# A change to a kernel

A Trainium2 kernel in raw Bass. Each change is traced through the code before it is run; then its result is given, and at the end why.

## The inputs

From the reference program:

~~~python
kernel_name = 'mk_xattn_ffn_d1_seqx_r8_b7cc3f'
~~~

The reference program's inputs, by name, type and shape:

~~~text
x: float32 [64, 64, 128]
ctx_1024: float32 [64, 64, 128]
mask_1x1xSxS2_ik0: int32 [1, 1, 64, 64]
L0_xattn_Wq: float32 [128, 128]
L0_xattn_bq: float32 [128]
L0_xattn_Wk: float32 [128, 128]
L0_xattn_bk: float32 [128]
L0_xattn_Wv: float32 [128, 128]
L0_xattn_bv: float32 [128]
L0_xattn_Wo: float32 [128, 128]
L0_xattn_bo: float32 [128]
L0_ffn_Wr: float32 [128, 8]
L0_ffn_br: float32 [8]
L0_ffn_ln_g: float32 [128]
L0_ffn_ln_b: float32 [128]
L0_ffn_W1: float32 [8, 128, 512]
L0_ffn_b1: float32 [8, 512]
L0_ffn_W2: float32 [8, 512, 128]
L0_ffn_b2: float32 [8, 128]
~~~

## The kernel

This version passes the check below. Parts that the changes do not touch are left out, as marked.

~~~python
from contextlib import ExitStack
import numpy as np
import concourse.bass as bass
from concourse import mybir
F32, BF16, I32 = mybir.dt.float32, mybir.dt.bfloat16, mybir.dt.int32
ALU = mybir.AluOpType
ACT = mybir.ActivationFunctionType
AX = mybir.AxisListType
NB, S, D, H = 64, 64, 128, 16
DK = D // H
E, F = 8, 512
T = NB * S
P = 128
NP = T // P
FC = F // P
SLOTS = (T + E * (P - 1)) // P
ROWS = (E * T + SLOTS * P + P - 1) // P * P
DUMMY = T
EPS = 1e-5
MASKED = -1e9
WP = F + FC * D + FC + D
TB = T.bit_length() - 1
def at(h, u, k, n):
    turn, buf = h + (u + k) // n, (u + k) % n
    return n * turn + buf, turn, buf
def wait(eng, sem, value):
    if not (isinstance(value, int) and value <= 0):
        eng.wait_ge(sem, value)
def steps(eng, step, first, main, last, n):
    for j in range(first, n * main[0]):
        step(j // n, j % n)
    with eng.Fori(main[0], main[1]) as h:
        for u in range(n):
            step(h, u)
    for j in range(n * main[1], last):
        step(j // n, j % n)
def build(nc, x, ctxT, mask, wqT, bq, wkT, bk, wvT, bv, woT, bo, wr, br, ln_g, ln_b, wpk, out):
    rows = nc.dram_tensor("rows_dram", [T + P, 2 * D], F32).ap()
    table = nc.dram_tensor("table_dram", [ROWS, 2], I32).ap()
    with ExitStack() as ctx:
        def sb(name, shape, dt=F32):
            return ctx.enter_context(nc.sbuf_tensor(name, shape, dt))
        def sem(name):
            return ctx.enter_context(nc.semaphore(name))
# ... lines 45 to 51 left out
        ident = sb("ident", [P, P])
        eye2 = sb("eye2", [S, 2, S], BF16)
        before = sb("before", [P, P], BF16)
# ... lines 55 to 59 left out
        tokid = sb("tokid", [P, NP], I32)
        maski = sb("maski", [P, S], I32)
        maskf = sb("maskf", [P, S])
        rowany = sb("rowany", [P, 1])
        pen = sb("pen", [S, 4, S], BF16)
        tinit = sb("tinit", [P, ROWS // P, 2], I32)
        zrow = sb("zrow", [P, 2 * D])
        X = sb("X", [P, NP, D])
        C = sb("C", [P, 2, P])
        Cv = sb("Cv", [P, 2, P])
# ... lines 70 to 74 left out
        GT = sb("GT", [P, 2, 3, P])
        QT = sb("QT", [P, 2, P])
        KT = sb("KT", [P, 2, P])
        Kb = sb("Kb", [P, 2, 4, P])
        VB = sb("VB", [P, 2, 2, H // 2, 2, DK + 1])
        Pr = sb("Pr", [P, 2, H * S])
        mx = sb("mx", [P, 2, H])
        PT = sb("PT", [P, 2, H * S])
        rsum = sb("rsum", [P, 2, H])
        On = sb("On", [P, 2, D])
        xb = sb("xb", [P, 2, D])
        row = sb("row", [P, 2, 2 * D])
        xt = sb("xt", [P, 2, D])
        st2 = sb("st2", [P, 2, 6])
        mv2 = sb("mv2", [P, 2, 2])
        ve2 = sb("ve2", [P, 2, 2])
        rs2 = sb("rs2", [P, 2, 2])
        half = sb("half", [P, 2])
        lg = sb("lg", [P, 2, E])
        lmx = sb("lmx", [P, 2, 1])
        lsub = sb("lsub", [P, 2, E])
        lex = sb("lex", [P, 2, E])
        lsum = sb("lsum", [P, 2, 1])
# ... lines 98 to 101 left out
        pt1 = sb("pt1", [P, 2, E])
        pt2 = sb("pt2", [P, 2, E])
        posf = sb("posf", [P, 2, 1])
        posi = sb("posi", [P, 2, 1], I32)
        ent = sb("ent", [P, 2, 2], I32)
        cnt = sb("cnt", [1, E])
        cnti = sb("cnti", [1, E], I32)
        blki = sb("blki", [1, E], I32)
# ... lines 110 to 113 left out
        se = sb("se", [1, SLOTS])
        sc_ = sb("sc_", [1, SLOTS])
        siota = sb("siota", [1, SLOTS])
        sr = sb("sr", [1, SLOTS])
        sr2 = sb("sr2", [1, SLOTS])
        slotf = sb("slotf", [1, 2, SLOTS])
        slot = sb("slot", [1, 2, SLOTS], I32)
        R, NW, LA = 8, 4, 8
        ENT = sb("ENT", [P, SLOTS, 2], I32)
        WR = sb("WR", [P, NW, WP])
        G = sb("G", [P, R, 2 * D])
        xg = sb("xg", [P, 2, P])
        hT = sb("hT", [P, 2, F])
        yb = sb("yb", [P, 2, D])
        ot = sb("ot", [P, R, D])
        ps = ctx.enter_context(nc.psum_tensor("ps", [P, 8, 512], F32))
        psG = ps[:, 6, 0:384].rearrange("p (a b) -> p a b", a=3)
        psQ, psK, psV = ps[:, 7, 0:128], ps[:, 7, 128:256], ps[:, 7, 256:384]
        psPV, psO, psL, psR = ps[:, 6, 0:144], ps[:, 6, 144:272], ps[:, 6, 272:280], ps[:, 6, 280:288]
        psS = ps[:, 0:4, 0:256]
        s_w = [sem(f"w_in_{n}") for n in ("proj", "small", "mask")]
        s_const = sem("consts")
        s_bqs = sem("bqs_ready")
        s_pen = sem("penalty_ready")
        s_init = sem("tables_initialised")
        s_cdve = sem("dve_consts")
        x_in = [sem(f"x_in{u}") for u in range(2)]
        c_in = [sem(f"c_in{u}") for u in range(2)]
# ... lines 142 to 148 left out
        s_pv, s_nm, s_wo = sem("pv"), sem("normed"), sem("out_proj")
        s_x1, s_r2, s_xt2, s_lg = sem("residual_stats"), sem("ln2_rstd"), sem("ln2"), sem("logits")
        s_rt, s_ex, s_rk, s_pos = sem("routed"), sem("gate_sum"), sem("ranks"), sem("places")
        r_out = [sem(f"row_out{u}") for u in range(2)]
        e_out = [sem(f"entry_out{u}") for u in range(2)]
        s_tot, s_slot = sem("totals"), sem("slot_table")
        e_in = [sem(f"entries_in{u}") for u in range(R)]
        w_in = [sem(f"expert_in{u}") for u in range(NW)]
        g_in = [sem(f"rows_in{u}") for u in range(R)]
        o_out = [sem(f"result_out{u}") for u in range(R)]
        b_tx, b_xg, b_up = sem("b_transposed"), sem("b_xT"), sem("b_up")
        b_ra, b_rd = sem("b_relu_act"), sem("b_relu_dve")
        b_dn, b_y, b_o = sem("b_down"), sem("b_y"), sem("b_result")
        block = ctx.enter_context(nc.Block())
        A1 = NP + 5
        def pair(h, u, k):
            p = at(h, u, k, 2)
            return None if isinstance(h, int) and not 0 <= p[0] < NP else p
        def w1_of(s, c):
            return WR[:, s % NW, P * c:P * c + P]
        def w2_of(s, c):
            return WR[:, s % NW, F + D * c:F + D * c + D]
        def b1_of(s, c):
            return WR[:, s % NW, F + FC * D + c:F + FC * D + c + 1]
        def b2_of(s):
            return WR[:, s % NW, F + FC * D + FC:WP]
        def h_ps(s, c):
            return ps[:, 2 * (s % 2) + c // 2, P * (c % 2):P * (c % 2) + P]
        @block.sync
        def _(sp):
            def load(h, u):
                if (t := pair(h, u, 5)):
                    p, n, q = t
                    wait(sp, x_in[q], 16 * n)
                    sp.dma_start(X[:, bass.ds(p, 1), :], x[bass.ds(p * P, P), :].rearrange("t (o d) -> t o d", o=1)).then_inc(x_in[q], 16)
                if (t := pair(h, u, 4)):
                    p, n, q = t
                    wait(sp, s_pj, p - 1)
                    sp.dma_start(C[:, q, :], ctxT[:, bass.ds(p * P, P)]).then_inc(c_in[q], 16)
                if (t := pair(h, u, 2)):
                    p, n, q = t
                    wait(sp, s_pj, p + 1)
                    sp.dma_start(Cv[:, q, :], ctxT[:, bass.ds(p * P, P)]).then_inc(cv_in[q], 16)
            def step(h, u):
                load(h, u)
                if (t := pair(h, u, -4)):
                    p, n, q = t
                    sp.wait_ge(s_xt2, 2 * p + 2)
                    sp.dma_start(rows[bass.ds(p * P, P), :], row[:, q, :]).then_inc(r_out[q], 16)
            load(-3, 1)
            sp.dma_start(Wq[:], wqT).then_inc(s_w[0], 16)
            load(-2, 0)
            sp.dma_start(Wk[:], wkT).then_inc(s_w[0], 16)
            sp.dma_start(Wv[:], wvT).then_inc(s_w[0], 16)
            sp.dma_start(Wo[:], woT).then_inc(s_w[0], 16)
            load(-2, 1)
            load(-1, 0)
            load(-1, 1)
            for j in range(0, A1):
                step(j // 2, j % 2)
            sp.wait_ge(s_slot, 1)
            for q in range(2):
                sp.wait_ge(r_out[q], 16 * (NP // 2))
                sp.wait_ge(e_out[q], 16 * (NP // 2))
            def first_row(s):
                return sp.value_load(slot[0:1, 1, s:s + 1], min_val=0, max_val=ROWS - P)
            for s in range(SLOTS):
                for t in range(2 * s if s <= LA else s + LA, 2 * s + 2 if s < LA else s + LA + 1):
                    if t < SLOTS:
                        wait(sp, e_in[t % R], 16 * (t // R))
                        sp.dma_start(ENT[:, t:t + 1, :], table[bass.ds(first_row(t), P), :].rearrange("t (o d) -> t o d", o=1)).then_inc(e_in[t % R], 16)
                w = s % NW
                wait(sp, w_in[w], 16 * (s // NW))
                wait(sp, b_y, s - NW + 1)
                sp.dma_start(WR[:, w:w + 1, :], wpk[bass.ds((first_row(s) >> TB) & (E - 1), 1)].rearrange("o p n -> p o n")).then_inc(w_in[w], 16)
            for q in range(R):
                sp.wait_ge(o_out[q], 16 * len(range(q, SLOTS, R)))
        @block.gpsimd
        def _(pool):
            g = nc.gpsimd
            g.memset(ident[:], 0.0).then_inc(s_const, 1)
            g.memset(eye2[:], 0.0).then_inc(s_const, 1)
            g.memset(ones[:], 1.0).then_inc(s_const, 1)
            g.memset(hm16[:], 1.0).then_inc(s_const, 1)
            pool.wait_ge(s_const, 4)
            g.affine_select(out=ident[:], in_=ident[:], compare_op=ALU.not_equal, fill=1.0, base=0,
                            pattern=[[-1, P]], channel_multiplier=1).then_inc(s_const, 1)
            g.affine_select(out=eye2[:], in_=eye2[:], compare_op=ALU.not_equal, fill=1.0, base=0,
                            pattern=[[0, 2], [-1, S]], channel_multiplier=1).then_inc(s_const, 1)
# ... lines 238 to 246 left out
            g.iota(desc[:], pattern=[[-1, E]], base=E, channel_multiplier=0,
                   allow_small_or_imprecise_dtypes=True).then_inc(s_const, 1)
            g.iota(tokid[:], pattern=[[P, NP]], base=0, channel_multiplier=1).then_inc(s_const, 1)
            g.iota(sl[:], pattern=[[1, SLOTS], [0, E]], base=0, channel_multiplier=0,
                   allow_small_or_imprecise_dtypes=True).then_inc(s_const, 1)
            g.iota(siota[:], pattern=[[1, SLOTS]], base=0, channel_multiplier=0,
                   allow_small_or_imprecise_dtypes=True).then_inc(s_const, 1)
            g.memset(zrow[:], 0.0).then_inc(s_const, 1)
            g.iota(tinit[:], pattern=[[0, ROWS // P], [-DUMMY, 2]], base=DUMMY, channel_multiplier=0).then_inc(s_const, 1)
            pool.wait_ge(s_const, 16)
            pool.dma_start(table.rearrange("(p r) c -> p r c", p=P), tinit[:]).then_inc(s_init, 16)
            pool.dma_start(rows[T:T + P, :], zrow[:]).then_inc(s_init, 16)
            g.memset(half[:], -0.5).then_inc(s_const, 1)
            pool.wait_ge(s_const, 17)
            pool.wait_ge(s_cdve, 3)
            pool.wait_ge(s_bo, 2)
            last_entry, last_row, last_token = (g.to_reg(n) for n in (ROWS - 1, T + P - 1, T - 1))
            def settle(bound):
                g.reg_alu(bound, bound, (1 << 16) - 1, ALU.bitwise_and)
            def step(h, u):
                if (t := pair(h, u, 3)):
                    p, n, q = t
                    pool.wait_ge(s_ln1, 3 * p + 3)
                    wait(pool, s_xn, p - 1)
                    g.tensor_tensor(out=rs1[:, q, :], in0=ve1[:, q, :], in1=half[:, 0:1], op=ALU.pow).then_inc(s_r1, 1)
                if (t := pair(h, u, -2)):
                    p, n, q = t
                    pool.wait_ge(x_in[q], 16 * (n + 1))
                    wait(pool, s_x1, 5 * (p - 2) + 1)
                    g.tensor_tensor(out=xb[:, q:q + 1, :], in0=X[:, bass.ds(p, 1), :], in1=bo_e[:, None, :],
                                    op=ALU.add).then_inc(s_xb, 1)
                if (t := pair(h, u, -3)):
                    p, n, q = t
                    pool.wait_ge(s_x1, 5 * p + 5)
                    wait(pool, s_xt2, 2 * (p - 1))
                    g.tensor_tensor(out=rs2[:, q, :], in0=ve2[:, q, :], in1=half[:], op=ALU.pow).then_inc(s_r2, 1)
                if (t := pair(h, u, 2)):
                    p, n, q = t
                    pool.wait_ge(s_k, p + 1)
                    wait(pool, s_s, p - 1)
                    g.tensor_tensor(out=Kb[:, q, :, :], in0=KT[:, q:q + 1, :].to_broadcast([P, 4, P]),
                                    in1=hmask[:, :, None].to_broadcast([P, 4, P]), op=ALU.mult).then_inc(s_kb, 1)
                if (t := pair(h, u, -5)):
                    p, n, q = t
                    pool.wait_ge(s_pos, 6 * p + 6)
                    if isinstance(p, int) and p == 0:
                        pool.wait_ge(s_init, 32)
                    settle(last_entry)
                    g.indirect_dma_start(out=table, out_offset=bass.IndirectOffsetOnAxis(ap=posi[:, q, :], axis=0),
                                         in_=ent[:, q, :], in_offset=None, bounds_check=last_entry,
                                         oob_is_err=False).then_inc(e_out[q], 16)
            for j in range(-3, A1):
                step(j // 2, j % 2)
            for s in range(-4, SLOTS + 1):
                if s + 4 < SLOTS:
                    t = s + 4
                    q = t % R
                    pool.wait_ge(e_in[q], 16 * (t // R + 1))
                    wait(pool, b_o, t - R + 1)
                    settle(last_row)
                    g.indirect_dma_start(out=G[:, q, :], out_offset=None, in_=rows,
                                         in_offset=bass.IndirectOffsetOnAxis(ap=ENT[:, t, 0:1], axis=0),
                                         bounds_check=last_row, oob_is_err=False).then_inc(g_in[q], 16)
                if s >= 1:
                    t = s - 1
                    q = t % R
                    pool.wait_ge(b_o, t + 1)
                    settle(last_token)
                    g.indirect_dma_start(out=out, out_offset=bass.IndirectOffsetOnAxis(ap=ENT[:, t, 0:1], axis=0),
                                         in_=ot[:, q, :], in_offset=None, bounds_check=last_token,
                                         oob_is_err=False).then_inc(o_out[q], 16)
        @block.scalar
        def _(act):
            a = nc.scalar
            act.dma_start(maski[0:S, :], mask).then_inc(s_w[2], 16)
            act.dma_start(maski[S:P, :], mask).then_inc(s_w[2], 16)
            for n, v in enumerate((bq, bk, ln_g, ln_b, bv)):
                act.dma_start(cols[:, n:n + 1], v.rearrange("(d o) -> d o", o=1)).then_inc(s_w[1], 16)
            act.dma_start(bo_r[:], bo.rearrange("(o d) -> o d", o=1).to_broadcast([P, D])).then_inc(s_w[1], 16)
            act.dma_start(br_r[:], br.rearrange("(o d) -> o d", o=1).to_broadcast([P, E])).then_inc(s_w[1], 16)
# ... lines 327 to 333 left out
            def step(h, u):
                i = 2 * h + u
                def probs_copy(m):
                    if (t := pair(h, u, -1)):
                        p, n, q = t
                        if m == 0:
                            wait(act, s_pv, p - 1)
                        act.wait_ge(s_x, 2 * p + m + 1)
                        a.activation(PT[:, q, 512 * m:512 * m + 512], ps[:, 4 + m, :], ACT.Copy).then_inc(s_pt, 1)
                probs_copy(0)
                there = [k for k, d in enumerate((2, -3, -4)) if pair(h, u, d)]
                if there:
                    lo, hi = there[0], there[-1] + 1
                    act.wait_ge(s_t, i + 3)
                    a.activation(GT[:, u, lo:hi, :], psG[:, lo:hi, :], ACT.Copy).then_inc(s_g, 1)
                probs_copy(1)
                if (t := pair(h, u, -5)):
                    p, n, q = t
                    act.wait_ge(s_rt, 7 * p + 3)
                    wait(act, s_pos, 6 * (p - 1))
                    a.activation(lex[:, q, :], lsub[:, q, :], ACT.Exp, accum_out=lsum[:, q, :]).then_inc(s_ex, 1)
                if (t := pair(h, u, 0)):
                    p, n, q = t
                    act.wait_ge(s_sm, 2 * p + 2)
                    a.activation(Pr[:, q, :], Pr[:, q, :], ACT.Exp, scale=rowany[:, 0:1]).then_inc(s_p, 1)
                if (t := pair(h, u, 2)):
                    p, n, q = t
                    act.wait_ge(s_pj, i + 3)
                    wait(act, s_s, p - 1)
                    a.activation(QT[:, q, :], psQ, ACT.Identity, bias=bqs[:, 0:1], scale=scale).then_inc(s_q, 1)
                    wait(act, s_kb, p - 1)
                    a.activation(KT[:, q, :], psK, ACT.Identity, bias=cols[:, 1:2]).then_inc(s_k, 1)
                if (t := pair(h, u, 0)):
                    p, n, q = t
                    act.wait_ge(s_pj, i + 3)
                    wait(act, s_pv, p - 1)
                    for h2 in range(2):
                        for b in range(2):
                            src = psV[64 * b:64 * b + 64, :].rearrange("k (j t d) -> k j t d", t=2, d=DK)
                            a.activation(VB[64 * h2:64 * h2 + 64, q, b, :, h2, 0:DK], src[:, :, h2, :],
                                         ACT.Copy).then_inc(s_v, 1)
            for j in range(-2, A1):
                step(j // 2, j % 2)
            for s in range(-1, SLOTS):
                if s + 1 < SLOTS:
                    t = s + 1
                    act.wait_ge(b_tx, t + 1)
                    wait(act, b_up, t - 1)
                    a.activation(xg[:, t % 2, :], ps[:, 4 + t % 2, 0:P], ACT.Identity,
                                 bias=cols[:, 3:4], scale=cols[:, 2:3]).then_inc(b_xg, 1)
                if s >= 0:
                    act.wait_ge(b_up, s + 1)
                    wait(act, b_dn, s - 1)
                    for c in range(2):
                        a.activation(hT[:, s % 2, P * c:P * c + P], h_ps(s, c), ACT.Relu,
                                     bias=b1_of(s, c)).then_inc(b_ra, 1)
        @block.vector
        def _(dve):
# ... lines 392 to 401 left out
            dve.wait_ge(s_w[2], 32)
            v.tensor_scalar(maskf[:], maski[:], 0, None, ALU.not_equal).then_inc(s_pen, 1)
            dve.wait_ge(s_pen, 1)
            v.tensor_reduce(out=rowany[:], in_=maskf[:], axis=AX.X, op=ALU.max).then_inc(s_pen, 1)
            v.tensor_scalar(pen[:], maskf[0:S, None, :].to_broadcast([S, 4, S]), -1.0, -MASKED, ALU.add, ALU.mult).then_inc(s_pen, 1)
            dve.wait_ge(s_const, 16)
            dve.wait_ge(s_w[1], 16 * 8)
            dve.wait_ge(s_bo, 1)
            v.tensor_tensor(out=bo_e[:], in0=bo_r[:], in1=psV[:, 0:D], op=ALU.add).then_inc(s_bo, 1)
            def step(h, u):
                new = pair(h, u, 3)
# ... lines 413 to 417 left out
                if (t := pair(h, u, 2)):
# ... lines 419 to 421 left out
                    v.tensor_scalar(xn[:, q:q + 1, :], X[:, bass.ds(p, 1), :], mv1[:, q, 0:1], rs1[:, q, :],
                                    ALU.subtract, ALU.mult).then_inc(s_xn, 1)
                if (t := pair(h, u, -4)):
                    p, n, q = t
                    dve.wait_ge(s_r2, p + 1)
                    wait(dve, s_t, p + 5)
                    v.tensor_scalar(xt[:, q, :], row[:, q, 0:D], mv2[:, q, 0:1], rs2[:, q, 0:1],
                                    ALU.subtract, ALU.mult).then_inc(s_xt2, 1)
                    v.tensor_scalar(row[:, q, D:2 * D], row[:, q, 0:D], mv2[:, q, 0:1], rs2[:, q, 1:2],
                                    ALU.subtract, ALU.mult).then_inc(s_xt2, 1)
                if new:
                    p, n, q = new
                    v.bn_aggr(out=mv1[:, q, :], in_=st1[:, q, :]).then_inc(s_ln1, 1)
                if (t := pair(h, u, -5)):
                    p, n, q = t
                    dve.wait_ge(s_rt, 7 * p + 1)
                    v.tensor_reduce(out=lmx[:, q, :], in_=lg[:, q, :], axis=AX.X, op=ALU.max).then_inc(s_rt, 1)
                    dve.wait_ge(s_rt, 7 * p + 2)
                    wait(dve, s_ex, p - 1)
# ... lines 441 to 479 left out
                if res:
                    p, n, q = res
                    dve.wait_ge(s_wo, p + 1)
                    dve.wait_ge(s_xb, p + 1)
                    wait(dve, r_out[q], 16 * n)
                    v.tensor_tensor(out=row[:, q, 0:D], in0=psO, in1=xb[:, q, :], op=ALU.add).then_inc(s_x1, 1)
                if (t := pair(h, u, -4)):
                    p, n, q = t
                    dve.wait_ge(s_lg, p + 1)
                    v.tensor_tensor(out=lg[:, q, :], in0=psL, in1=br_r[:], op=ALU.add).then_inc(s_rt, 1)
                if res:
                    p, n, q = res
                    dve.wait_ge(s_x1, 5 * p + 1)
                    v.bn_stats(out=st2[:, q, :], in_=row[:, q, 0:D]).then_inc(s_x1, 1)
                    dve.wait_ge(s_x1, 5 * p + 2)
                old = pair(h, u, -5)
                if old:
                    p, n, q = old
                    dve.wait_ge(s_rk, p + 1)
                    v.tensor_tensor(out=pt1[:, q, :], in0=psR, in1=eoff[:], op=ALU.add).then_inc(s_pos, 1)
                if res:
                    p, n, q = res
# ... lines 502 to 506 left out
                if res:
                    p, n, q = res
                    dve.wait_ge(s_x1, 5 * p + 3)
                    wait(dve, s_r2, p - 1)
                    v.tensor_scalar(ve2[:, q, 0:1], mv2[:, q, 1:2], EPS, None, ALU.add).then_inc(s_x1, 1)
                    v.tensor_scalar(ve2[:, q, 1:2], mv2[:, q, 1:2], 1 + EPS, EPS * EPS, ALU.mult, ALU.add).then_inc(s_x1, 1)
                if old:
                    p, n, q = old
                    dve.wait_ge(s_pos, 6 * p + 2)
                    v.tensor_reduce(out=posf[:, q, :], in_=pt2[:, q, :], axis=AX.X, op=ALU.add).then_inc(s_pos, 1)
                    wait(dve, e_out[q], 16 * n)
                    v.tensor_scalar(ent[:, q, 0:1], tokid[:, bass.ds(p, 1)], 0, None, ALU.add).then_inc(s_pos, 1)
                    dve.wait_ge(s_ex, p + 1)
                    v.reciprocal(ent[:, q, 1:2].bitcast(F32), lsum[:, q, :]).then_inc(s_pos, 1)
                    dve.wait_ge(s_pos, 6 * p + 3)
                    v.tensor_copy(posi[:, q, :], posf[:, q, :]).then_inc(s_pos, 1)
            for j in range(-3, A1):
                step(j // 2, j % 2)
            k = [0]
            s_tab = s_cdve
            base = 3
            def link(ins):
                k[0] += 1
                ins.then_inc(s_tab, 1)
                dve.wait_ge(s_tab, base + k[0])
# ... lines 532 to 543 left out
            link(v.tensor_reduce(out=sc_[:], in_=lc[:], axis=AX.X, op=ALU.max))
            link(v.tensor_tensor(out=sr[:], in0=siota[:], in1=sc_[:], op=ALU.subtract))
            link(v.tensor_scalar(sr2[:], sr[:], float(P), None, ALU.mult))
            link(v.scalar_tensor_tensor(out=slotf[:, 1, :], in0=se[:], scalar=float(T), in1=sr2[:], op0=ALU.mult, op1=ALU.add))
            link(v.tensor_scalar(slotf[:, 0, :], se[:], float(E - 1), None, ALU.min))
            v.tensor_copy(slot[:], slotf[:]).then_inc(s_slot, 1)
            dve.wait_ge(s_slot, 1)
            for s in range(SLOTS + 1):
                if s < SLOTS:
                    dve.wait_ge(b_up, s + 1)
                    wait(dve, b_dn, s - 1)
                    for c in range(2, FC):
                        v.tensor_scalar(hT[:, s % 2, P * c:P * c + P], h_ps(s, c), b1_of(s, c), 0.0,
                                        ALU.add, ALU.max).then_inc(b_rd, 1)
                if s >= 1:
                    t = s - 1
                    q = t % R
                    wait(dve, o_out[q], 16 * (t // R))
                    dve.wait_ge(b_dn, t + 1)
                    v.tensor_tensor(out=yb[:, t % 2, :], in0=ps[:, 6 + t % 2, 0:D], in1=b2_of(t), op=ALU.add).then_inc(b_y, 1)
                    dve.wait_ge(b_y, t + 1)
                    v.scalar_tensor_tensor(out=ot[:, q, :], in0=yb[:, t % 2, :], scalar=ENT[:, t, 1:2].bitcast(F32),
                                           in1=G[:, q, 0:D], op0=ALU.mult, op1=ALU.add).then_inc(b_o, 1)
        @block.tensor
        def _(pe):
            mm = nc.tensor.matmul
            pe.wait_ge(s_const, 16)
            pe.wait_ge(s_pen, 3)
            pe.wait_ge(s_w[0], 64)
            pe.wait_ge(s_w[1], 16 * 8)
            mm(psV, cols[:, 4:5].to_broadcast([P, P]), Wo[:], start=True, stop=True).then_inc(s_bo, 1)
            def step(h, u):
                i = 2 * h + u
                if (t := pair(h, u, 0)):
# ... lines 578 to 591 left out
                def probs_t(m):
                    if (t := pair(h, u, -1)):
                        p, n, q = t
                        pe.wait_ge(s_p, p + 1)
                        wait(pe, s_pt, 2 * p + m - 1)
                        for j in range(4):
                            last = nc.tensor.transpose(ps[:, 4 + m, 128 * j:128 * j + 128],
                                                       Pr[:, q, 128 * (4 * m + j):128 * (4 * m + j) + 128], ident[:])
                        last.then_inc(s_x, 1)
# ... lines 601 to 662 left out
            for j in range(-2, A1):
                step(j // 2, j % 2)
            pe.wait_ge(s_rt, 7 * NP)
            pe.wait_ge(s_v, 4 * NP)
            mm(ps[0:1, 7, 0:E], ones[:, 0:1], seen[:, NP % 2, :], start=True, stop=True).then_inc(s_tot, 1)
            pe.wait_ge(s_slot, 1)
            for s in range(-1, SLOTS + 1):
                if s + 1 < SLOTS:
                    t = s + 1
                    pe.wait_ge(g_in[t % R], 16 * (t // R + 1))
                    wait(pe, b_xg, t - 1)
                    nc.tensor.transpose(ps[:, 4 + t % 2, 0:P], G[:, t % R, D:2 * D], ident[:]).then_inc(b_tx, 1)
                if 0 <= s < SLOTS:
                    pe.wait_ge(w_in[s % NW], 16 * (s // NW + 1))
                    pe.wait_ge(b_xg, s + 1)
                    wait(pe, b_ra, 2 * (s - 1))
                    wait(pe, b_rd, 2 * (s - 1))
                    for c in range(FC):
                        last = mm(h_ps(s, c), w1_of(s, c), xg[:, s % 2, :], start=True, stop=True)
                    last.then_inc(b_up, 1)
                if s >= 1:
                    t = s - 1
                    wait(pe, b_y, t - 1)
                    for c in range(FC):
                        if c < 2:
                            pe.wait_ge(b_ra, 2 * t + c + 1)
                        else:
                            pe.wait_ge(b_rd, 2 * t + c - 1)
                        last = mm(ps[:, 6 + t % 2, 0:D], hT[:, t % 2, P * c:P * c + P], w2_of(t, c),
                                  start=(c == 0), stop=(c == FC - 1))
                    last.then_inc(b_dn, 1)
_NAMES = ["x", "ctxT", "mask", "wqT", "bq", "wkT", "bk", "wvT", "bv", "woT", "bo", "wr", "br", "ln_g", "ln_b", "wpk"]
def kernel(**inputs):
# ... lines 696 to 714 left out
    for n in _NAMES:
        arrays[f"in_{n}"] = np.ascontiguousarray(laid[n])
        aps.append(nc.dram_tensor(f"in_{n}", arrays[f"in_{n}"].shape, mybir.dt.from_np(arrays[f"in_{n}"].dtype),
                                  kind="ExternalInput").ap())
    out = nc.dram_tensor("out_0", (T, D), F32, kind="ExternalOutput").ap()
# ... lines 720 to 723 left out
~~~

## The check

Each version is built for the chip and then run in the instruction-level simulator with its race detector on. The run must end, and the outputs must be finite and agree with the reference within bounds. A version can fail by a data race, a semaphore race, a deadlock, NaN or inf, wrong values, a read of memory that it has not written, or a refusal by the build. The simulator fills memory that was never written with NaN and refuses most reads of bytes that still belong to an earlier tile.

## Change 1, to the kernel above

~~~diff
--- before.py
+++ after.py
@@ -18,6 +18,8 @@
 DUMMY = T
 EPS = 1e-5
 MASKED = -1e9
+RW = D + 4
+RING = 8
 WP = F + FC * D + FC + D
 TB = T.bit_length() - 1
 def at(h, u, k, n):
@@ -35,8 +37,8 @@
     for j in range(n * main[1], last):
         step(j // n, j % n)
 def build(nc, x, ctxT, mask, wqT, bq, wkT, bk, wvT, bv, woT, bo, wr, br, ln_g, ln_b, wpk, out):
-    rows = nc.dram_tensor("rows_dram", [T + P, 2 * D], F32).ap()
-    table = nc.dram_tensor("table_dram", [ROWS, 2], I32).ap()
+    rows = nc.dram_tensor("rows_dram", [E * T + P, RW], F32).ap()
+    blocks = rows[0:E * T, :].rearrange("(e j t) c -> j t e c", e=E, t=P)
     with ExitStack() as ctx:
         def sb(name, shape, dt=F32):
             return ctx.enter_context(nc.sbuf_tensor(name, shape, dt))
@@ -62,8 +64,7 @@
         maskf = sb("maskf", [P, S])
         rowany = sb("rowany", [P, 1])
         pen = sb("pen", [S, 4, S], BF16)
-        tinit = sb("tinit", [P, ROWS // P, 2], I32)
-        zrow = sb("zrow", [P, 2 * D])
+        empty = sb("empty", [P, RW])
         X = sb("X", [P, NP, D])
         C = sb("C", [P, 2, P])
         Cv = sb("Cv", [P, 2, P])
@@ -83,12 +84,11 @@
         rsum = sb("rsum", [P, 2, H])
         On = sb("On", [P, 2, D])
         xb = sb("xb", [P, 2, D])
-        row = sb("row", [P, 2, 2 * D])
+        row = sb("row", [P, RING, RW])
         xt = sb("xt", [P, 2, D])
         st2 = sb("st2", [P, 2, 6])
         mv2 = sb("mv2", [P, 2, 2])
         ve2 = sb("ve2", [P, 2, 2])
-        rs2 = sb("rs2", [P, 2, 2])
         half = sb("half", [P, 2])
         lg = sb("lg", [P, 2, E])
         lmx = sb("lmx", [P, 2, 1])
@@ -102,8 +102,7 @@
         pt1 = sb("pt1", [P, 2, E])
         pt2 = sb("pt2", [P, 2, E])
         posf = sb("posf", [P, 2, 1])
-        posi = sb("posi", [P, 2, 1], I32)
-        ent = sb("ent", [P, 2, 2], I32)
+        posi = sb("posi", [P, RING, 1], I32)
         cnt = sb("cnt", [1, E])
         cnti = sb("cnti", [1, E], I32)
         blki = sb("blki", [1, E], I32)
@@ -118,10 +117,11 @@
         sr2 = sb("sr2", [1, SLOTS])
         slotf = sb("slotf", [1, 2, SLOTS])
         slot = sb("slot", [1, 2, SLOTS], I32)
-        R, NW, LA = 8, 4, 8
-        ENT = sb("ENT", [P, SLOTS, 2], I32)
+        R, NW, LA, NA = 6, 3, 2, 2
+        xh = sb("xh", [P, 2, P])
+        W1 = sb("W1", [P, E, F])
         WR = sb("WR", [P, NW, WP])
-        G = sb("G", [P, R, 2 * D])
+        G = sb("G", [P, R, RW])
         xg = sb("xg", [P, 2, P])
         hT = sb("hT", [P, 2, F])
         yb = sb("yb", [P, 2, D])
@@ -132,10 +132,11 @@
         psPV, psO, psL, psR = ps[:, 6, 0:144], ps[:, 6, 144:272], ps[:, 6, 272:280], ps[:, 6, 280:288]
         psS = ps[:, 0:4, 0:256]
         s_w = [sem(f"w_in_{n}") for n in ("proj", "small", "mask")]
+        s_we = sem("w_in_experts")
+        s_empty, s_fill = sem("empty_row"), sem("rows_emptied")
         s_const = sem("consts")
         s_bqs = sem("bqs_ready")
         s_pen = sem("penalty_ready")
-        s_init = sem("tables_initialised")
         s_cdve = sem("dve_consts")
         x_in = [sem(f"x_in{u}") for u in range(2)]
         c_in = [sem(f"c_in{u}") for u in range(2)]
@@ -149,11 +150,10 @@
         s_pv, s_nm, s_wo = sem("pv"), sem("normed"), sem("out_proj")
         s_x1, s_r2, s_xt2, s_lg = sem("residual_stats"), sem("ln2_rstd"), sem("ln2"), sem("logits")
         s_rt, s_ex, s_rk, s_pos = sem("routed"), sem("gate_sum"), sem("ranks"), sem("places")
-        r_out = [sem(f"row_out{u}") for u in range(2)]
-        e_out = [sem(f"entry_out{u}") for u in range(2)]
+        r_out = [sem(f"row_out{u}") for u in range(RING)]
         s_tot, s_slot = sem("totals"), sem("slot_table")
-        e_in = [sem(f"entries_in{u}") for u in range(R)]
         w_in = [sem(f"expert_in{u}") for u in range(NW)]
+        b_xh, b_w1, b_w2 = sem("b_normed"), sem("b_w1_staged"), sem("b_w2_staged")
         g_in = [sem(f"rows_in{u}") for u in range(R)]
         o_out = [sem(f"result_out{u}") for u in range(R)]
         b_tx, b_xg, b_up = sem("b_transposed"), sem("b_xT"), sem("b_up")
@@ -189,12 +189,12 @@
                     p, n, q = t
                     wait(sp, s_pj, p + 1)
                     sp.dma_start(Cv[:, q, :], ctxT[:, bass.ds(p * P, P)]).then_inc(cv_in[q], 16)
+            def fill(j):
+                sp.dma_start(blocks[j], empty[:, None, :].to_broadcast([P, E, RW])).then_inc(s_fill, 16)
             def step(h, u):
                 load(h, u)
-                if (t := pair(h, u, -4)):
-                    p, n, q = t
-                    sp.wait_ge(s_xt2, 2 * p + 2)
-                    sp.dma_start(rows[bass.ds(p * P, P), :], row[:, q, :]).then_inc(r_out[q], 16)
+                if 0 < h * 2 + u + 1 < NP:
+                    fill(h * 2 + u + 1)
             load(-3, 1)
             sp.dma_start(Wq[:], wqT).then_inc(s_w[0], 16)
             load(-2, 0)
@@ -202,30 +202,41 @@
             sp.dma_start(Wv[:], wvT).then_inc(s_w[0], 16)
             sp.dma_start(Wo[:], woT).then_inc(s_w[0], 16)
             load(-2, 1)
+            for e in range(0, E, 2):
+                sp.dma_start(W1[:, e:e + 2, :], wpk[e:e + 2, :, 0:F].rearrange("e p n -> p e n")).then_inc(s_we, 16)
+            sp.wait_ge(s_empty, 2)
+            sp.dma_start(rows[E * T:E * T + P, :], empty[:]).then_inc(s_fill, 16)
+            fill(0)
             load(-1, 0)
             load(-1, 1)
             for j in range(0, A1):
                 step(j // 2, j % 2)
             sp.wait_ge(s_slot, 1)
-            for q in range(2):
-                sp.wait_ge(r_out[q], 16 * (NP // 2))
-                sp.wait_ge(e_out[q], 16 * (NP // 2))
-            def first_row(s):
-                return sp.value_load(slot[0:1, 1, s:s + 1], min_val=0, max_val=ROWS - P)
-            for s in range(SLOTS):
-                for t in range(2 * s if s <= LA else s + LA, 2 * s + 2 if s < LA else s + LA + 1):
-                    if t < SLOTS:
-                        wait(sp, e_in[t % R], 16 * (t // R))
-                        sp.dma_start(ENT[:, t:t + 1, :], table[bass.ds(first_row(t), P), :].rearrange("t (o d) -> t o d", o=1)).then_inc(e_in[t % R], 16)
+            for q in range(RING):
+                sp.wait_ge(r_out[q], 16 * (NP // RING))
+            def expert(s):
                 w = s % NW
+                ex = sp.value_load(slot[0:1, 0, s:s + 1], min_val=0, max_val=E - 1)
                 wait(sp, w_in[w], 16 * (s // NW))
                 wait(sp, b_y, s - NW + 1)
-                sp.dma_start(WR[:, w:w + 1, :], wpk[bass.ds((first_row(s) >> TB) & (E - 1), 1)].rearrange("o p n -> p o n")).then_inc(w_in[w], 16)
+                sp.dma_start(WR[:, w:w + 1, F:WP], wpk[bass.ds(ex, 1), :, F:WP].rearrange("o p n -> p o n")).then_inc(w_in[w], 16)
+            for s in range(SLOTS):
+                first = sp.value_load(slot[0:1, 1, s:s + 1], min_val=0, max_val=E * T)
+                wait(sp, g_in[s % R], 16 * (s // R))
+                wait(sp, o_out[s % R], 16 * (s // R))
+                sp.dma_start(G[:, s % R, :], rows[bass.ds(first, P), :]).then_inc(g_in[s % R], 16)
+                if s >= LA:
+                    expert(s - LA)
+            for s in range(SLOTS - LA, SLOTS):
+                expert(s)
             for q in range(R):
                 sp.wait_ge(o_out[q], 16 * len(range(q, SLOTS, R)))
         @block.gpsimd
         def _(pool):
             g = nc.gpsimd
+            g.memset(empty[:], 0.0).then_inc(s_empty, 1)
+            pool.wait_ge(s_empty, 1)
+            g.memset(empty[:, RW - 2:RW - 1].bitcast(I32), DUMMY).then_inc(s_empty, 1)
             g.memset(ident[:], 0.0).then_inc(s_const, 1)
             g.memset(eye2[:], 0.0).then_inc(s_const, 1)
             g.memset(ones[:], 1.0).then_inc(s_const, 1)
@@ -251,16 +262,11 @@
                    allow_small_or_imprecise_dtypes=True).then_inc(s_const, 1)
             g.iota(siota[:], pattern=[[1, SLOTS]], base=0, channel_multiplier=0,
                    allow_small_or_imprecise_dtypes=True).then_inc(s_const, 1)
-            g.memset(zrow[:], 0.0).then_inc(s_const, 1)
-            g.iota(tinit[:], pattern=[[0, ROWS // P], [-DUMMY, 2]], base=DUMMY, channel_multiplier=0).then_inc(s_const, 1)
-            pool.wait_ge(s_const, 16)
-            pool.dma_start(table.rearrange("(p r) c -> p r c", p=P), tinit[:]).then_inc(s_init, 16)
-            pool.dma_start(rows[T:T + P, :], zrow[:]).then_inc(s_init, 16)
             g.memset(half[:], -0.5).then_inc(s_const, 1)
-            pool.wait_ge(s_const, 17)
+            pool.wait_ge(s_const, 15)
             pool.wait_ge(s_cdve, 3)
             pool.wait_ge(s_bo, 2)
-            last_entry, last_row, last_token = (g.to_reg(n) for n in (ROWS - 1, T + P - 1, T - 1))
+            last_row, last_token = (g.to_reg(n) for n in (E * T - 1, T - 1))
             def settle(bound):
                 g.reg_alu(bound, bound, (1 << 16) - 1, ALU.bitwise_and)
             def step(h, u):
@@ -278,8 +284,7 @@
                 if (t := pair(h, u, -3)):
                     p, n, q = t
                     pool.wait_ge(s_x1, 5 * p + 5)
-                    wait(pool, s_xt2, 2 * (p - 1))
-                    g.tensor_tensor(out=rs2[:, q, :], in0=ve2[:, q, :], in1=half[:], op=ALU.pow).then_inc(s_r2, 1)
+                    g.tensor_tensor(out=row[:, p % RING, D:D + 2], in0=ve2[:, q, :], in1=half[:], op=ALU.pow).then_inc(s_r2, 1)
                 if (t := pair(h, u, 2)):
                     p, n, q = t
                     pool.wait_ge(s_k, p + 1)
@@ -289,32 +294,20 @@
                 if (t := pair(h, u, -5)):
                     p, n, q = t
                     pool.wait_ge(s_pos, 6 * p + 6)
-                    if isinstance(p, int) and p == 0:
-                        pool.wait_ge(s_init, 32)
-                    settle(last_entry)
-                    g.indirect_dma_start(out=table, out_offset=bass.IndirectOffsetOnAxis(ap=posi[:, q, :], axis=0),
-                                         in_=ent[:, q, :], in_offset=None, bounds_check=last_entry,
-                                         oob_is_err=False).then_inc(e_out[q], 16)
+                    pool.wait_ge(s_fill, 16 * (p + 2))
+                    settle(last_row)
+                    g.indirect_dma_start(out=rows, out_offset=bass.IndirectOffsetOnAxis(ap=posi[:, p % RING, :], axis=0),
+                                         in_=row[:, p % RING, :], in_offset=None, bounds_check=last_row,
+                                         oob_is_err=False).then_inc(r_out[p % RING], 16)
             for j in range(-3, A1):
                 step(j // 2, j % 2)
-            for s in range(-4, SLOTS + 1):
-                if s + 4 < SLOTS:
-                    t = s + 4
-                    q = t % R
-                    pool.wait_ge(e_in[q], 16 * (t // R + 1))
-                    wait(pool, b_o, t - R + 1)
-                    settle(last_row)
-                    g.indirect_dma_start(out=G[:, q, :], out_offset=None, in_=rows,
-                                         in_offset=bass.IndirectOffsetOnAxis(ap=ENT[:, t, 0:1], axis=0),
-                                         bounds_check=last_row, oob_is_err=False).then_inc(g_in[q], 16)
-                if s >= 1:
-                    t = s - 1
-                    q = t % R
-                    pool.wait_ge(b_o, t + 1)
-                    settle(last_token)
-                    g.indirect_dma_start(out=out, out_offset=bass.IndirectOffsetOnAxis(ap=ENT[:, t, 0:1], axis=0),
-                                         in_=ot[:, q, :], in_offset=None, bounds_check=last_token,
-                                         oob_is_err=False).then_inc(o_out[q], 16)
+            for t in range(SLOTS):
+                q = t % R
+                pool.wait_ge(b_o, t + 1)
+                settle(last_token)
+                g.indirect_dma_start(out=out, out_offset=bass.IndirectOffsetOnAxis(ap=G[:, q, D + 2:D + 3].bitcast(I32), axis=0),
+                                     in_=ot[:, q, :], in_offset=None, bounds_check=last_token,
+                                     oob_is_err=False).then_inc(o_out[q], 16)
         @block.scalar
         def _(act):
             a = nc.scalar
@@ -374,17 +367,26 @@
                                          ACT.Copy).then_inc(s_v, 1)
             for j in range(-2, A1):
                 step(j // 2, j % 2)
-            for s in range(-1, SLOTS):
-                if s + 1 < SLOTS:
+            act.wait_ge(s_slot, 1)
+            act.wait_ge(s_we, 64)
+            def stage_w1(s):
+                ex = act.value_load(slot[0:1, 0, s:s + 1], min_val=0, max_val=E - 1)
+                wait(act, b_up, s - NW + 1)
+                a.activation(WR[:, s % NW:s % NW + 1, 0:F], W1[:, bass.ds(ex, 1), :], ACT.Copy).then_inc(b_w1, 1)
+            for s in range(-2, SLOTS):
+                if 0 <= s + 1 < SLOTS:
                     t = s + 1
                     act.wait_ge(b_tx, t + 1)
                     wait(act, b_up, t - 1)
                     a.activation(xg[:, t % 2, :], ps[:, 4 + t % 2, 0:P], ACT.Identity,
                                  bias=cols[:, 3:4], scale=cols[:, 2:3]).then_inc(b_xg, 1)
+                if s + 2 < SLOTS:
+                    stage_w1(s + 2)
                 if s >= 0:
                     act.wait_ge(b_up, s + 1)
+                    act.wait_ge(w_in[s % NW], 16 * (s // NW + 1))
                     wait(act, b_dn, s - 1)
-                    for c in range(2):
+                    for c in range(NA):
                         a.activation(hT[:, s % 2, P * c:P * c + P], h_ps(s, c), ACT.Relu,
                                      bias=b1_of(s, c)).then_inc(b_ra, 1)
         @block.vector
@@ -404,7 +406,7 @@
             dve.wait_ge(s_pen, 1)
             v.tensor_reduce(out=rowany[:], in_=maskf[:], axis=AX.X, op=ALU.max).then_inc(s_pen, 1)
             v.tensor_scalar(pen[:], maskf[0:S, None, :].to_broadcast([S, 4, S]), -1.0, -MASKED, ALU.add, ALU.mult).then_inc(s_pen, 1)
-            dve.wait_ge(s_const, 16)
+            dve.wait_ge(s_const, 15)
             dve.wait_ge(s_w[1], 16 * 8)
             dve.wait_ge(s_bo, 1)
             v.tensor_tensor(out=bo_e[:], in0=bo_r[:], in1=psV[:, 0:D], op=ALU.add).then_inc(s_bo, 1)
@@ -425,10 +427,11 @@
                     p, n, q = t
                     dve.wait_ge(s_r2, p + 1)
                     wait(dve, s_t, p + 5)
-                    v.tensor_scalar(xt[:, q, :], row[:, q, 0:D], mv2[:, q, 0:1], rs2[:, q, 0:1],
+                    v.tensor_scalar(xt[:, q, :], row[:, p % RING, 0:D], mv2[:, q, 0:1], row[:, p % RING, D:D + 1],
                                     ALU.subtract, ALU.mult).then_inc(s_xt2, 1)
-                    v.tensor_scalar(row[:, q, D:2 * D], row[:, q, 0:D], mv2[:, q, 0:1], rs2[:, q, 1:2],
-                                    ALU.subtract, ALU.mult).then_inc(s_xt2, 1)
+                    dve.wait_ge(s_xt2, 2 * p + 1)
+                    v.tensor_scalar(row[:, p % RING, D:D + 1], mv2[:, q, 0:1], row[:, p % RING, D + 1:D + 2], -1.0,
+                                    ALU.mult, ALU.mult).then_inc(s_xt2, 1)
                 if new:
                     p, n, q = new
                     v.bn_aggr(out=mv1[:, q, :], in_=st1[:, q, :]).then_inc(s_ln1, 1)
@@ -481,8 +484,8 @@
                     p, n, q = res
                     dve.wait_ge(s_wo, p + 1)
                     dve.wait_ge(s_xb, p + 1)
-                    wait(dve, r_out[q], 16 * n)
-                    v.tensor_tensor(out=row[:, q, 0:D], in0=psO, in1=xb[:, q, :], op=ALU.add).then_inc(s_x1, 1)
+                    wait(dve, r_out[p % RING], 16 * (p // RING))
+                    v.tensor_tensor(out=row[:, p % RING, 0:D], in0=psO, in1=xb[:, q, :], op=ALU.add).then_inc(s_x1, 1)
                 if (t := pair(h, u, -4)):
                     p, n, q = t
                     dve.wait_ge(s_lg, p + 1)
@@ -490,7 +493,7 @@
                 if res:
                     p, n, q = res
                     dve.wait_ge(s_x1, 5 * p + 1)
-                    v.bn_stats(out=st2[:, q, :], in_=row[:, q, 0:D]).then_inc(s_x1, 1)
+                    v.bn_stats(out=st2[:, q, :], in_=row[:, p % RING, 0:D]).then_inc(s_x1, 1)
                     dve.wait_ge(s_x1, 5 * p + 2)
                 old = pair(h, u, -5)
                 if old:
@@ -514,12 +517,11 @@
                     p, n, q = old
                     dve.wait_ge(s_pos, 6 * p + 2)
                     v.tensor_reduce(out=posf[:, q, :], in_=pt2[:, q, :], axis=AX.X, op=ALU.add).then_inc(s_pos, 1)
-                    wait(dve, e_out[q], 16 * n)
-                    v.tensor_scalar(ent[:, q, 0:1], tokid[:, bass.ds(p, 1)], 0, None, ALU.add).then_inc(s_pos, 1)
+                    v.tensor_scalar(row[:, p % RING, D + 2:D + 3].bitcast(I32), tokid[:, bass.ds(p, 1)], 0, None, ALU.add).then_inc(s_pos, 1)
                     dve.wait_ge(s_ex, p + 1)
-                    v.reciprocal(ent[:, q, 1:2].bitcast(F32), lsum[:, q, :]).then_inc(s_pos, 1)
+                    v.reciprocal(row[:, p % RING, D + 3:RW], lsum[:, q, :]).then_inc(s_pos, 1)
                     dve.wait_ge(s_pos, 6 * p + 3)
-                    v.tensor_copy(posi[:, q, :], posf[:, q, :]).then_inc(s_pos, 1)
+                    v.tensor_copy(posi[:, p % RING, :], posf[:, q, :]).then_inc(s_pos, 1)
             for j in range(-3, A1):
                 step(j // 2, j % 2)
             k = [0]
@@ -544,15 +546,27 @@
             link(v.tensor_reduce(out=sc_[:], in_=lc[:], axis=AX.X, op=ALU.max))
             link(v.tensor_tensor(out=sr[:], in0=siota[:], in1=sc_[:], op=ALU.subtract))
             link(v.tensor_scalar(sr2[:], sr[:], float(P), None, ALU.mult))
-            link(v.scalar_tensor_tensor(out=slotf[:, 1, :], in0=se[:], scalar=float(T), in1=sr2[:], op0=ALU.mult, op1=ALU.add))
+            link(v.scalar_tensor_tensor(out=sr[:], in0=se[:], scalar=float(T), in1=sr2[:], op0=ALU.mult, op1=ALU.add))
+            link(v.tensor_scalar(slotf[:, 1, :], sr[:], float(E * T), None, ALU.min))
             link(v.tensor_scalar(slotf[:, 0, :], se[:], float(E - 1), None, ALU.min))
             v.tensor_copy(slot[:], slotf[:]).then_inc(s_slot, 1)
             dve.wait_ge(s_slot, 1)
+            def norm(t):
+                q = t % R
+                dve.wait_ge(g_in[q], 16 * (t // R + 1))
+                wait(dve, b_tx, t - 1)
+                v.tensor_scalar(xh[:, t % 2, :], G[:, q, 0:D], G[:, q, D + 1:D + 2], G[:, q, D:D + 1],
+                                ALU.mult, ALU.add).then_inc(b_xh, 1)
+            norm(0)
+            norm(1)
             for s in range(SLOTS + 1):
                 if s < SLOTS:
                     dve.wait_ge(b_up, s + 1)
+                    dve.wait_ge(w_in[s % NW], 16 * (s // NW + 1))
+                    if s + 2 < SLOTS:
+                        norm(s + 2)
                     wait(dve, b_dn, s - 1)
-                    for c in range(2, FC):
+                    for c in range(NA, FC):
                         v.tensor_scalar(hT[:, s % 2, P * c:P * c + P], h_ps(s, c), b1_of(s, c), 0.0,
                                         ALU.add, ALU.max).then_inc(b_rd, 1)
                 if s >= 1:
@@ -562,12 +576,12 @@
                     dve.wait_ge(b_dn, t + 1)
                     v.tensor_tensor(out=yb[:, t % 2, :], in0=ps[:, 6 + t % 2, 0:D], in1=b2_of(t), op=ALU.add).then_inc(b_y, 1)
                     dve.wait_ge(b_y, t + 1)
-                    v.scalar_tensor_tensor(out=ot[:, q, :], in0=yb[:, t % 2, :], scalar=ENT[:, t, 1:2].bitcast(F32),
+                    v.scalar_tensor_tensor(out=ot[:, q, :], in0=yb[:, t % 2, :], scalar=G[:, q, D + 3:RW],
                                            in1=G[:, q, 0:D], op0=ALU.mult, op1=ALU.add).then_inc(b_o, 1)
         @block.tensor
         def _(pe):
             mm = nc.tensor.matmul
-            pe.wait_ge(s_const, 16)
+            pe.wait_ge(s_const, 15)
             pe.wait_ge(s_pen, 3)
             pe.wait_ge(s_w[0], 64)
             pe.wait_ge(s_w[1], 16 * 8)
@@ -669,25 +683,26 @@
             for s in range(-1, SLOTS + 1):
                 if s + 1 < SLOTS:
                     t = s + 1
-                    pe.wait_ge(g_in[t % R], 16 * (t // R + 1))
+                    pe.wait_ge(b_xh, t + 1)
                     wait(pe, b_xg, t - 1)
-                    nc.tensor.transpose(ps[:, 4 + t % 2, 0:P], G[:, t % R, D:2 * D], ident[:]).then_inc(b_tx, 1)
+                    nc.tensor.transpose(ps[:, 4 + t % 2, 0:P], xh[:, t % 2, :], ident[:]).then_inc(b_tx, 1)
                 if 0 <= s < SLOTS:
-                    pe.wait_ge(w_in[s % NW], 16 * (s // NW + 1))
+                    pe.wait_ge(b_w1, s + 1)
                     pe.wait_ge(b_xg, s + 1)
-                    wait(pe, b_ra, 2 * (s - 1))
-                    wait(pe, b_rd, 2 * (s - 1))
+                    wait(pe, b_ra, NA * (s - 1))
+                    wait(pe, b_rd, (FC - NA) * (s - 1))
                     for c in range(FC):
                         last = mm(h_ps(s, c), w1_of(s, c), xg[:, s % 2, :], start=True, stop=True)
                     last.then_inc(b_up, 1)
                 if s >= 1:
                     t = s - 1
                     wait(pe, b_y, t - 1)
+                    pe.wait_ge(w_in[t % NW], 16 * (t // NW + 1))
                     for c in range(FC):
-                        if c < 2:
-                            pe.wait_ge(b_ra, 2 * t + c + 1)
+                        if c < NA:
+                            pe.wait_ge(b_ra, NA * t + c + 1)
                         else:
-                            pe.wait_ge(b_rd, 2 * t + c - 1)
+                            pe.wait_ge(b_rd, (FC - NA) * t + c - NA + 1)
                         last = mm(ps[:, 6 + t % 2, 0:D], hT[:, t % 2, P * c:P * c + P], w2_of(t, c),
                                   start=(c == 0), stop=(c == FC - 1))
                     last.then_inc(b_dn, 1)
~~~

### Trace

1. The diff, in order.
 - Constants: RW = D+4 = 132 and RING = 8.
 - `rows` becomes [E*T+P, RW] and `blocks` is a view of it; `table` goes.
 - SBUF: `tinit`, `zrow`, `rs2`, `ent`, `ENT` go; `empty`, `xh`, `W1` come; `row` and `posi` get 8 slots; `G` narrows to 132 columns; R=6, NW=3, LA=2, NA=2.
 - Semaphores: `s_init`, `e_out`, `e_in` go; `s_we`, `s_empty`, `s_fill`, `b_xh`, `b_w1`, `b_w2` come; `r_out` has 8.
 - Sync: `fill(j)`, W1 loads, direct G loads, expert tails F:WP.
 - GpSimd: memsets of `empty`, s_const totals, rstd into `row`, one scatter into `rows`.
 - Scalar: `stage_w1`. Vector: per-row shift, token, gate, `norm`. Tensor: transpose from `xh`, new counts.

2. Sizes. T=4096, NP=32, SLOTS=(4096+1016)//128=39, E*T=32768. WP=512+512+4+128=1156. W1 adds 16384 bytes per partition, xh 1024, row 2176, empty 528. G gives back 5024, WR 4624, tinit 295*8=2360, zrow 1024, ENT 312 and ot 1024. Net growth is near 5.7 KB. The full total cannot be formed, since declarations are left out.

3. s_const. The old code reached 16 with zrow and tinit, then 17 with half. Two go, so half is the fifteenth. `pool.wait_ge(s_const, 15)` and the Vector and Tensor waits of 15 agree and are the total. Some Vector lines before them are left out.

4. `empty`. The zero memset is waited for by `pool.wait_ge(s_empty, 1)`, then column RW-2=130 gets DUMMY as I32. Sync waits for s_empty 2 before either reading DMA. Column D+2=130 is where the final scatter reads the token, so an unfilled row carries 4096, beyond `last_token`=4095, and is skipped. Shapes: `blocks[j]` is [128, 8, 132] and the broadcast source is the same. `step` is called with Python integers, so `0 < h * 2 + u + 1 < NP` is an ordinary test.

5. Who issues the fills? The dummy DMA and `fill(0)` come first, then step j issues `fill(j + 1)` for j=0 to 30. That is 33 DMAs, all `.then_inc(s_fill, 16)`, total 528. Nothing in Sync waits on s_fill. Between fills stand only x_in, s_pj and the load waits, none of which depends on a fill.

6. Who waits? GpSimd at tile p: `pool.wait_ge(s_fill, 16 * (p + 2))`. For p=0 it wants 32, meant as dummy plus fill(0). That happens at GpSimd step 5, after s_pos 6. By then Sync can have issued several more: its step j waits for x_in, for s_pj up to j+3 for Cv and for s_pj j+3 for C, and the projections for early tiles supply those s_pj counts. At step 0 it issues fill(1) after s_pj ≥ 3; Tile 0's routing trails its projection by several steps, so fill(1) and later ones are in flight with fill(0).

7. Can a different set of increments meet 32? Each fill raises s_fill as its engines finish, engine by engine. The Trainium skill's DMA page says that completion on a queue is not FIFO, and warns that with two DMAs in flight on one semaphore a wait for 16·(k+1) can pass before DMA k has landed, because DMA k+1's early completions fill the count. So, if fill(p) and fill(p+1) can both still be in flight at tile p's wait, its count can be met by the earlier ones' increments, part of fill(p) and part of fill(p+1). For p=15 the wait is 272, with later fills possibly pending. Only p=31, at 528, is the total.

8. Does another order close it? Compare x_in in the same queue: `wait(sp, x_in[q], 16 * n)` stands before each reuse, leaving one DMA per semaphore in flight. The fills have no such line. No chain from s_pj, s_slot or r_out back to Sync orders fill(j) before fill(j+1). W1 also has four DMAs on s_we, but its only reader waits for the total of 64, so that one closes. The consequence for memory: tile p's scatter writes rows e*T+rank, with rank below 128(p+1), inside blocks 0 to p. A fill of one of those blocks still landing would overwrite them, so a DRAM race could accompany the semaphore race.

9. Row ring. The residual add waits `r_out[p % RING]` 16*(p//8), so a slot's previous scatter is done. GpSimd writes D:D+2 after s_x1 5p+5. Vector reads D for xt, waits s_xt2 2p+1, then overwrites D with -mean*rstd. The scatter waits s_pos 6p+6, later on Vector's strict FIFO, and token and gate are counted in s_pos. r_out ends at 64 per slot; Sync waits 16*4=64. This closes.

10. Expert phase for cycles. G(6) needs o_out of slot 0, whose expert(0) was issued at s=2. stage_w1(3) waits b_up 1, following up(0). norm(2) waits b_tx 1, and Tensor transposes slot 0 first. Tensor's transpose of s+1 needs norm(s+1), done in Vector's iteration s-1, which needs up(s-1), issued earlier. No cycle appears. WR columns 0:F and F:WP have separate writers, guarded by b_up and b_y.

11. G and final reads. The first index is capped at E*T, so E*T+P rows stay in bounds. G reuse waits o_out; Vector's and GpSimd's reads precede that count. xh reuse waits b_tx t-1. Counts with NA=2 equal the old ones. w_in is waited for before issue again, one DMA per semaphore.

12. Weighing. Buffers, bounds and cycles hold where visible. The certain defect is s_fill: if nothing else orders them, up to 33 unordered DMAs on one semaphore, waited for at intermediate values. The wait at p=0 is met first, before any damaged row could be read. The forecast is a semaphore race, with a DRAM race on `rows` second. The remaining doubt is whether the detector takes one queue's increments as ordered.

Verdict before the run: it fails with a semaphore race (chance of passing: 14 in 100).

### Result

The version failed with a semaphore race.

~~~text
SemaphoreRace: Pool (I-2106) waits for semaphore $105 rows_emptied >= 512, which can be met by SP (I-280) (incremented it to 512) and also by SP (I-281) (incremented it to 528): on hardware the wait may pass after either.
~~~

## Trying a fix

Step 7 found it. The reported 512 is Pool's wait for p=30: fill(30) (I-280) raises `rows_emptied` to 512, fill(31) (I-281) to 528. Each fill must wait for its predecessors, inside `fill`; waiting for 528 at p=0 would deadlock against Pool's earlier tiles.

~~~diff
--- before.py
+++ after.py
@@ -191,4 +191,5 @@
                     sp.dma_start(Cv[:, q, :], ctxT[:, bass.ds(p * P, P)]).then_inc(cv_in[q], 16)
             def fill(j):
+                sp.wait_ge(s_fill, 16 * (j + 1))
                 sp.dma_start(blocks[j], empty[:, None, :].to_broadcast([P, E, RW])).then_inc(s_fill, 16)
             def step(h, u):
~~~

Before fill(j) the dummy and j fills are issued, so the new wait at 16*(j+1) is reachable, and fill(p+1) follows every increment that Pool's 16*(p+2) counts. The fills need nothing from Pool, so no cycle arises. Remaining risks are a race hidden so far: scatters sharing `rows` with later fills, which touch other blocks, or the shift in `row`, covered by Vector order through s_pos. Both look closed. Chance of passing: 84 in 100.

The patched version passed the check.

The pass confirms that holding each fill behind its predecessors removes the race; the patched version was not run on a chip. It cures the fault and gives up the overlap of one fill with the next; a load queued behind a fill can still overlap that fill, though no earlier one. "Each fill must wait for its predecessors" is too strong: separate semaphores would do. "Pool's earlier tiles" is wrong: behind a wait at p=0 stand its later tiles, and that deadlock rests on left-out lines. "The fills need nothing from Pool" is not shown either: Sync reaches most fills behind loads that wait for `s_pj`, whose producer is left out, and Vector's `xn` reads `rs1`, which Pool writes. The printed lines show that Pool's wait at tile p counts no fill after `fill(p)`, and the patched run ended, so it met no deadlock.

## Why change 1 failed

The rule is the Trainium skill's DMA page: completion on one queue is not FIFO, so a later DMA's early increments can fill a shared count. Before the change, `pool.wait_ge(s_init, 32)` asked for the total of its two DMAs, so no uncounted increment existed.

By that page a chip could be harmed too (not run): a late fill could overwrite scattered rows with `DUMMY`, so those tokens would never reach `out`.

The trace in hindsight. Steps 5 to 7 decided it: 33 DMAs of 16 each, no Sync wait on `s_fill`, intermediate GpSimd waits, and the skill's shared-semaphore warning. Step 6's "are in flight with fill(0)" is too strong: the code does not show that they are. In Pool's program order step 12's "The wait at p=0 is met first" holds, but the message names the wait at p=30 and does not say why.

Step 12's "up to 33 unordered DMAs" is too strong: Sync's `x_in` wait already covers an X load queued behind older fills, and left-out lines behind `s_pj` matter too, since `r_out` also throttles Vector from tile 8 on. For the same reason step 5's "none of which depends on a fill" is not shown: Vector's `r_out` wait follows a scatter that waits on `s_fill`, and this reaches `s_pj` if the left-out projections wait on Vector. Such a chain would hold back only fills several tiles later, not `fill(j + 1)` behind `fill(j)`.

The result settles the doubt whether one queue's increments count as ordered: they do not. The DRAM race of step 8 was not reported. In the patched version GpSimd's wait at tile p can pass only once the dummy and `fill(0)` to `fill(p)` have landed, which covers the blocks that its scatter writes.

To carry over. When a change puts several DMAs on one semaphore and a consumer waits for an intermediate total, check that every increment beyond that total is ordered after the wait, or after the increments that the wait counts; the same queue does not order their completion. An issuer that waits for the counted DMAs before it issues the next one gives that order, and separate semaphores avoid the need for it.
